# A change to a kernel

A Trainium2 kernel in raw Bass. Each change is traced through the code before it is run; then its result is given, and at the end why.

## The inputs

The reference program's inputs, by name, type and shape:

~~~text
x: float32 [16, 128, 128]
ctx_1024: float32 [16, 128, 128]
L0_xattn_w_q: float32 [128, 128]
L0_xattn_b_q: float32 [128]
L0_xattn_w_k: float32 [128, 128]
L0_xattn_b_k: float32 [128]
L0_xattn_w_v: float32 [128, 128]
L0_xattn_b_v: float32 [128]
L0_xattn_w_out: float32 [128, 128]
L0_xattn_b_out: float32 [128]
L0_ffn_router_w: float32 [16, 128]
L0_ffn_router_b: float32 [16]
L0_ffn_expert_w: float32 [16, 128, 128]
L1_xattn_gamma_x: float32 [128]
L1_xattn_beta_x: float32 [128]
L1_xattn_gamma_l: float32 [128]
L1_xattn_beta_l: float32 [128]
L1_xattn_Wq: float32 [128, 512]
L1_xattn_Wkv: float32 [128, 1024]
L1_xattn_Wo: float32 [512, 128]
L1_ffn_Wqkv: float32 [6, 128, 3072]
L1_ffn_q_scale: float32 [6, 64]
L1_ffn_k_scale: float32 [6, 64]
L1_ffn_Wo: float32 [6, 1024, 128]
L1_ffn_ln_g: float32 [6, 128]
L1_ffn_ln_b: float32 [6, 128]
L1_ffn_W1: float32 [6, 128, 682]
L1_ffn_b1: float32 [6, 682]
L1_ffn_W2: float32 [6, 341, 128]
L1_ffn_b2: float32 [6, 128]
~~~

## The kernel

This version passes the check below. Parts that the changes do not touch are left out, as marked.

~~~python
from contextlib import ExitStack
import concourse.bass as bass
from concourse import mybir
F32 = mybir.dt.float32
BF16 = mybir.dt.bfloat16
F32R = mybir.dt.float32r
ALU = mybir.AluOpType
ACT = mybir.ActivationFunctionType
AX = mybir.AxisListType
B, S, D = 16, 128, 128
HALF = D // 2
UNITS = 4 * B
UNROLL = 8
# ... lines 14 to 19 stand in the diff
LAYERS, L_HEADS, L_DIM, WINDOW = 6, 16, 64, 32
L_INNER = L_HEADS * L_DIM
W_CHUNKS = 3 * L_INNER // 512
BAND = 2 * WINDOW
WINDOWS = S // WINDOW
PIECES = ((0, 1), (2, 3, 4), (5,))
FF = int(D * 4 * 2 / 3)
CHUNKS = [(c, min(128, FF - c)) for c in range(0, FF, 128)]
QK_SCALE = 8.0
MASKED = -1e30
K_IDENT, K_SHIFT, K_COS, K_SIN, K_COST, K_SINT, K_HEAD = 0, 128, 256, 384, 512, 640, 768
K_ALL = K_HEAD + A_HEADS
class Pipeline:
    def __init__(self, eng, stages, units, unroll, per_batch):
        self.eng, self.stages, self.units, self.unroll, self.per_batch = eng, stages, units, unroll, per_batch
        self.depth = max(skew for skew, _ in stages)
        assert self.depth <= unroll and units % unroll == 0 and unroll % per_batch == 0
    def slot(self, first_unit, first_batch, c):
        for skew, fn in self.stages:
            k = c - skew
            if isinstance(first_unit, int) and not 0 <= first_unit + k < self.units:
                continue
            fn(first_unit + k, first_batch + k // self.per_batch, k % self.unroll)
    def start(self, *slots):
        for c in slots:
            self.slot(0, 0, c)
    def steady(self):
        with self.eng.Fori(1, self.units // self.unroll) as i:
            for c in range(self.unroll):
                self.slot(i * self.unroll, i * (self.unroll // self.per_batch), c)
    def finish(self, *slots):
        for c in slots:
            self.slot(self.units, self.units // self.per_batch, c)
def drive(eng, stages, units, unroll, per_batch):
    pipe = Pipeline(eng, stages, units, unroll, per_batch)
    pipe.start(*range(unroll))
    pipe.steady()
    pipe.finish(*range(pipe.depth))
def build(nc, t, out):
    with ExitStack() as ctx:
        def sb(name, shape, dt=F32):
            return ctx.enter_context(nc.sbuf_tensor(name, shape, dt))
        def sem(name):
            return ctx.enter_context(nc.semaphore(name))
        def upto(before, n):
            return before + (max(n, 0) if isinstance(n, int) else n) + CREDIT
        bank = ctx.enter_context(nc.psum_tensor("bank", [128, 8, 512], F32))
        X = sb("X", [128, B, D])
# ... lines 68 to 73 left out
        ident = const[:, K_IDENT:K_IDENT + 128]
# ... lines 75 to 77 left out
        head_of = const[:, K_HEAD:K_HEAD + A_HEADS]
# ... lines 79 to 83 left out
        prob = sb("prob", [128, 2, 512])
        probT = sb("probT", [128, 2, 512])
        peak = sb("peak", [128, 2, 4])
        rsum = sb("rsum", [128, 2, 4])
# ... lines 88 to 91 left out
        n1 = sb("n1", [128, 2, D])
        n2 = sb("n2", [128, 2, D])
        nx = sb("nx", [128, 2, D])
        xs_part = sb("xs_part", [128, 2, 2, 128], F32R)
        w_high = sb("w_high", [128, 3 * L_INNER], F32R)
        w_low = sb("w_low", [128, 3 * L_INNER], F32R)
        l_sq = sb("l_sq", [128, 512])
        l_qkT = sb("l_qkT", [128, 2, 512])
        l_oT = sb("l_oT", [128, 2, 8, 128])
        wa_raw = l_sq[:].rearrange("p (k n) -> p k n", n=D)
        waT = sb("waT", [128, 4, D])
        a_bq = sb("a_bq", [128, 1])
        a_bk = sb("a_bk", [128, 1])
        a_bv = sb("a_bv", [128, D])
# ... lines 106 to 112 stand in the diff
                               for k in range(4))
        a_v = sb("a_v", [128, 2, A_HEADS, A_DIM + 1])
        a_y = sb("a_y", [128, 2, D])
        rw_raw = sb("rw_raw", [EXPERTS, D])
        rwT = sb("rwT", [128, EXPERTS])
        rb = sb("rb", [128, EXPERTS])
        m_st = sb("m_st", [128, B, 6])
        m_mv = sb("m_mv", [128, B, 2])
        m_rs = sb("m_rs", [128, B])
        m_xT = sb("m_xT", [128, B, 128])
# ... lines 123 to 172 left out
        ld_const, ld_x, ld_ctx, ld_a = (sem(n) for n in ("ld_const", "ld_x", "ld_ctx", "ld_a"))
        ld_m, ld_c, ld_sc, ld_raw, ld_lw, ld_fw = (sem(n) for n in ("ld_m", "ld_c", "ld_sc", "ld_raw", "ld_lw", "ld_fw"))
        preset = sem("preset")
# ... lines 176 to 188 left out
        a = stage_sems("a_", core + "stats ln_stat pool_ln ln_rstd n_done x_turned xT_done proj qk_done v_done "
                 "km_done o_turned oT_done out_done biased res_done")
        m = stage_sems("m_", "stats ln_stat pool_ln ln_rstd n_done turned xT_done logits shifted exp_done g_chain "
# ... lines 192 to 195 left out
        l = stage_sems("l_", core.replace("sub_done ", "") + "w_high_done w_split "
                 "x_turned x_high_done x_split qk_proj v_proj rot_done sq_done ss_done floored logged guessed newton rn_done "
                 "add_done qk_done qk_turned qkT_done v_done o_turned oT_done out_done res_done")
        f = stage_sems("f_", "xs stats stat pool_st rstd n_done turned nT_done hidden gelu_done h_done out_mm yb_done "
                 "y_done")
        block = ctx.enter_context(nc.Block())
        def apart(eng):
            eng.sem_inc(passed[eng.engine], 1)
# ... lines 204 to 206 left out
        def _(sp):
            sp.dma_start(const[:], t["const"]).then_inc(ld_const, 16)
            sp.dma_start(X[:], t["x"].rearrange("b s d -> s b d")).then_inc(ld_x, 16)
            for k, n in enumerate(("w_q", "w_k", "w_v", "w_out")):
                sp.dma_start(wa_raw[:, k, :], t["L0_xattn_" + n]).then_inc(ld_a, 16)
            sp.dma_start(CTX, t["ctx_1024"].rearrange("b s d -> s b d")).then_inc(ld_ctx, 16)
            for dst, n in ((a_bq, "b_q"), (a_bk, "b_k")):
                sp.dma_start(dst[:], t["L0_xattn_" + n].rearrange("(p a) -> p a", a=1)).then_inc(ld_a, 16)
            for dst, n in ((a_bv, "b_v"), (a_bo, "b_out")):
                sp.dma_start(dst[:], t["L0_xattn_" + n].partition_broadcast(128)).then_inc(ld_a, 16)
# ... lines 217 to 222 left out
            heads = "p (h s n) -> p h s n"
# ... lines 224 to 228 left out
            for w in range(WINDOWS):
                first = max(w - 1, 0) * WINDOW
                rows = slice(w * WINDOW, (w + 1) * WINDOW)
                for p in range(2):
                    sp.dma_start(l_mask[rows, p * BAND:(p + 1) * BAND],
                                 t["const_bf"][rows, 128 + first:128 + first + BAND]).then_inc(ld_c, 16)
# ... lines 235 to 244 left out
            def load_projections(ly, *pieces):
                for piece in pieces:
                    at = slice(512 * piece, 512 * piece + 512)
                    sp.dma_start(l_raw[:, at], layer("Wqkv", ly)[:, at]).then_inc(ld_raw, 16)
# ... lines 249 to 277 left out
            def next_x(ly, b, k):
                sp.wait_ge(l["x_turned"], upto(ly * B, b + 1))
                apart(sp)
                take_x(ly, b + 2, k)
            def serve_layer(ly, last):
# ... lines 283 to 304 left out
                if not last:
                    sp.wait_ge(l["out_done"], upto(0, (ly + 1) * B))
                    apart(sp)
                    load_output(ly + 1)
                    sp.wait_ge(f["y_done"], upto(0, ly * 4 + 1))
                    apart(sp)
# ... lines 311 to 321 left out
            for g in range(4):
                sp.wait_ge(summed, g + 1)
                sp.dma_start(out[4 * g:4 * g + 4].rearrange("b s d -> s b d"), X[:, 4 * g:4 * g + 4]).then_inc(stored, 16)
# ... lines 325 to 327 left out
        def _(pool):
            pool.memset(minus_half[:], -0.5)
            pool.memset(a_v[:, :, :, A_DIM:], 1.0)
# ... lines 331 to 334 left out
            pool.memset(xin[0:1, :, HALF:], 0.0).then_inc(preset, 1)
            pool.wait_ge(preset, 1)
            def rstd(dst, var, chain, n, done):
                apart(pool)
                pool.tensor_scalar(dst, var, LN_EPS, None, ALU.add).then_inc(chain, 1)
                pool.wait_ge(chain, upto(0, n + 1))
                pool.tensor_tensor(dst, dst, minus_half[:, 0:dst.shape[1]], ALU.pow).then_inc(done, 1)
            def a_rstd(u, b, j):
                if j % 4 == 0:
                    pool.wait_ge(a["ln_stat"], upto(0, b + 1))
                    rstd(ln_rs[:, 0:1], ln_mv[:, 0, 1:2], a["pool_ln"], b, a["ln_rstd"])
            def a_mask_k(u, b, j):
# ... lines 347 to 356 stand in the diff
                pool.wait_ge(m["ln_stat"], upto(0, g + 1))
                pool.tensor_scalar(m_rs[:, q], m_mv[:, q, 1], LN_EPS, None, ALU.add).then_inc(m["pool_ln"], 1)
                pool.wait_ge(m["pool_ln"], upto(0, g + 1))
                pool.tensor_tensor(m_rs[:, q], m_rs[:, q], minus_half[:, 0:4], ALU.pow).then_inc(m["ln_rstd"], 1)
            def m_sum(u, b, j):
                mix = m_mix[:, j].rearrange("p e n -> p (e n)")
                pool.wait_ge(m["mixed"], upto(0, b + 1))
                pool.tensor_tensor(mix[:, 0:4 * D], mix[:, 0:4 * D], mix[:, 4 * D:], ALU.add)\
                    .then_inc(m["sum_chain"], 1)
                pool.wait_ge(m["sum_chain"], upto(0, b * 2 + 1))
                pool.tensor_tensor(mix[:, 0:2 * D], mix[:, 0:2 * D], mix[:, 2 * D:4 * D], ALU.add)\
                    .then_inc(m["sum_chain"], 1)
                pool.wait_ge(m["sum_chain"], upto(0, b * 2 + 2))
                pool.wait_ge(m["res_done"], upto(0, b - 1))
                pool.tensor_tensor(m_acc[:, j], mix[:, 0:D], mix[:, D:2 * D], ALU.add).then_inc(m["summed"], 1)
            drive(pool, [(1, m_sum)], B, 2, 1)
            pool.wait_ge(ld_sc, 32)
            pool.tensor_scalar(l_sc[:, :, 0], l_sc[:, :, 0], QK_SCALE, None, ALU.mult).then_inc(scaled_q, 1)
            pool.wait_ge(scaled_q, 1)
            for k, at in enumerate((K_COS, K_SIN)):
                base = const[:, at:at + 2 * L_DIM]
                if k == 0:
                    v = l_sc[:]
                    ins = pool.tensor_tensor(
                        l_tab[:, :, 0].rearrange("p l q n -> p l (q n)"), v.rearrange("p l q n -> p l (q n)"),
                        base[:, None, :].broadcast_to([128, LAYERS, 2 * L_DIM]), ALU.mult)
                else:
                    for q in range(2):
                        ins = pool.tensor_tensor(
# ... lines 386 to 388 left out
                            .broadcast_to([128, LAYERS, 2, L_DIM // 2]), ALU.mult)
# ... lines 390 to 402 left out
            second = Pipeline(pool, [(0, c_rstd), (1, c_rstd2), (7, y_rstd)], UNITS, UNROLL, 4)
            second.start(*range(UNROLL))
            second.steady()
            def attention(ly):
                ub = ly * UNITS
                def l_add(u, b, j):
# ... lines 409 to 411 left out
                    pool.tensor_tensor(l_qk[:, k], l_rot[:, k, 0], l_rot[:, k, 1], ALU.add).then_inc(l["add_done"], 1)
                def l_norm(u, b, j):
# ... lines 414 to 416 left out
                    pool.tensor_tensor(t, l_s[:, k], y, ALU.mult).then_inc(l["newton"], 1)
                    pool.wait_ge(l["newton"], upto(3 * ub, 3 * u + 1))
                    pool.tensor_tensor(t, t, y, ALU.mult).then_inc(l["newton"], 1)
                    pool.wait_ge(l["newton"], upto(3 * ub, 3 * u + 2))
                    apart(pool)
                    pool.tensor_scalar(t, t, -0.5, 1.5, ALU.mult, ALU.add).then_inc(l["newton"], 1)
                    pool.wait_ge(l["newton"], upto(3 * ub, 3 * u + 3))
                    pool.tensor_tensor(l_rn[:, k], t, y, ALU.mult).then_inc(l["rn_done"], 1)
                def l_scale(u, b, j):
# ... lines 426 to 429 left out
                    pool.tensor_tensor(v, v, l_rn[:, k, :, None].broadcast_to([128, 8, L_DIM]),
                                       ALU.mult).then_inc(l["qk_done"], 1)
                return Pipeline(pool, [(4, l_norm), (3, l_add), (4, l_scale)], UNITS, UNROLL, 4)
            def feed_forward(ly, *groups):
                fb = ly * 4
                for g in groups:
                    yg = Y[:, 4 * g:4 * g + 4, :]
                    pool.wait_ge(f["stat"], upto(0, fb + g + 1))
                    apart(pool)
                    pool.tensor_scalar(f_rs[:], f_mv[:, :, 1], LN_EPS, None, ALU.add).then_inc(f["pool_st"], 1)
# ... lines 440 to 442 left out
                    pool.tensor_tensor(yg, yg, f_b2[:, None, :].broadcast_to([128, 4, D]),
                                       ALU.add).then_inc(f["yb_done"], 1)
# ... lines 445 to 449 left out
            def out_of_feed_forward(ly, nxt):
                feed_forward(ly, 1, 2, 3)
                if nxt is not None:
                    nxt.start(*range(UNROLL))
# ... lines 454 to 457 left out
            first.start(*range(2, UNROLL))
# ... lines 459 to 464 left out
        def _(pe):
            def turn(s, base, u, j):
                pe.wait_ge(s["exp_done"], upto(base, u + 1))
                pe.wait_ge(s["probT_done"], upto(base, u))
                for h in range(4):
                    ins = pe.transpose(bank[:, 5, h * 128:(h + 1) * 128], prob[:, j % 2, h * 128:(h + 1) * 128],
                                       ident)
                ins.then_inc(s["turned"], 1)
            pe.wait_ge(ld_const, 16)
            pe.wait_ge(ld_a, 16 * 8)
            for k in range(4):
                pe.transpose(bank[:, 2, k * 128:(k + 1) * 128], wa_raw[:, k, :], ident)
            pe.wait_ge(ld_m, 48)
            pe.transpose(bank[:, 1, 0:EXPERTS], rw_raw[:], ident[0:EXPERTS, 0:EXPERTS]).then_inc(w_turned, 1)
            pe.wait_ge(w_copied, 1)
            pe.wait_ge(preset, 1)
            def a_turn_x(u, b, j):
                if j % 4 == 0:
# ... lines 483 to 490 stand in the diff
                    pe.wait_ge(a["xT_done"], upto(0, b + 1))
                    pe.wait_ge(a["qk_done"], upto(0, b))
# ... lines 493 to 527 stand in the diff
                    ins = pe.matmul(bank[:, 0, b * EXPERTS:(b + 1) * EXPERTS], m_xT[:, b], rwT[:], start=True,
                                    stop=True)
                ins.then_inc(m["logits"], 1)
            for g in range(4):
                pe.wait_ge(m["n_done"], upto(0, g + 1))
                pe.wait_ge(m["xT_done"], upto(0, g - 1))
                for n in range(4):
                    ins = pe.transpose(bank[:, 1 + g % 2, n * 128:(n + 1) * 128], m_n[:, g % 2, n], ident)
                ins.then_inc(m["turned"], 1)
                if g > 0:
# ... lines 538 to 552 left out
            drive(pe, [(0, m_experts)], B, 2, 1)
            pe.wait_ge(ld_c, 16 * (10 + 2 * WINDOWS))
            def c_turn_x(u, b, j):
                if j % 4 == 0:
# ... lines 557 to 559 left out
                    pe.transpose(bank[:, 2, 0:128], nx[:, k], ident)
                    pe.transpose(bank[:, 2, 128:256], n2[:, k], ident).then_inc(c["x_turned"], 1)
# ... lines 562 to 568 left out
            def c_project(u, b, j):
                k, p = j // 4, j % 4
                w = slice(128 * p, 128 * p + 128)
# ... lines 572 to 578 left out
            def c_scores(u, b, j):
                pe.wait_ge(c["evac_done"], upto(0, u + 1))
                pe.wait_ge(c["rope_done"], upto(0, u + 1))
                pe.wait_ge(c["sub_done"], upto(0, u))
# ... lines 583 to 585 left out
                ins.then_inc(c["s_done"], 1)
            def c_pv(u, b, j):
                pe.wait_ge(c["probT_done"], upto(0, u + 1))
                pe.wait_ge(c["v_done"], upto(0, b * 2 + 2))
                pe.wait_ge(c["o_done"], upto(0, u))
# ... lines 591 to 597 left out
            def c_turn_o(u, b, j):
                pe.wait_ge(c["o_done"], upto(0, u + 1))
                pe.wait_ge(c["oT_done"], upto(0, u))
                pe.wait_ge(c["res_done"], upto(0, b))
                pe.transpose(bank[:, 7, 0:128], o[:, j % 2, 0:128], ident).then_inc(c["o_turned"], 1)
# ... lines 603 to 612 left out
            def attention(ly):
                ub, bb = ly * UNITS, ly * B
                def issued(mine, other, r):
                    at = [fn for _, fn in stages]
# ... lines 617 to 620 left out
                def values_read(mine, b, r):
                    v, x = (issued(mine, fn, r) for fn in (l_project_v, l_turn_x))
                    pe.wait_ge(l["v_done"], upto(ub, no_more(4 * b + v, UNITS)))
                    pe.wait_ge(l["x_split"], upto(bb, no_more(b + (x + 3) // 4, B)))
                def results_read(mine, b, r):
                    pv, turned = (issued(mine, fn, r) for fn in (l_pv, l_turn_o))
                    pe.wait_ge(l["o_done"], upto(ub, no_more(4 * b + pv, UNITS)))
                    pe.wait_ge(l["oT_done"], upto(ub, no_more(4 * b + turned, UNITS)))
                def l_turn_x(u, b, j):
                    if j % 4 == 0:
                        pe.wait_ge(ld_xin[j // 4], (ly * B + b - j // 4) * 16 + 32)
                        values_read(l_turn_x, b, 0)
                        pe.transpose(bank[:, 1, 256:384], xin[:, j // 4], ident).then_inc(l["x_turned"], 1)
# ... lines 634 to 651 left out
                def l_turn_qk(u, b, j):
                    pe.wait_ge(l["qk_done"], upto(ub, u + 1))
# ... lines 654 to 658 left out
                def l_turn(u, b, j):
                    pe.wait_ge(l["exp_done"], upto(ub, u + 1))
                    pe.wait_ge(l["probT_done"], upto(ub, u))
                    pe.wait_ge(l["o_done"], upto(ub, u))
# ... lines 663 to 665 left out
                    ins.then_inc(l["turned"], 1)
                def l_scores(u, b, j):
                    pe.wait_ge(l["qkT_done"], upto(ub, u + 1))
                    pe.wait_ge(l["exp_done"], upto(ub, u))
# ... lines 670 to 672 left out
                    for p in range(2):
                        for w in range(WINDOWS):
                            keys = 256 + 128 * p + max(w - 1, 0) * WINDOW
                            queries = 128 * p + w * WINDOW
                            for r in range(2):
                                rows = slice(64 * r, 64 * r + 64)
# ... lines 679 to 682 left out
                    ins.then_inc(l["s_done"], 1)
                def l_pv(u, b, j):
# ... lines 685 to 690 left out
                    values = ((l_v[:, k, 0], l_v[:, k, 0], l_v2[:, k], l_v3[:, k]),
                              (l_v3[:, k], l_v3[:, k], l_v2[:, k], l_v[:, k, 1]))
                    for r in range(2):
                        for w in range(WINDOWS):
                            for p in range(2):
                                rows = slice(64 * p, 64 * p + 64)
                                at = 256 + (L_DIM + 1) * r
# ... lines 698 to 702 left out
                def l_turn_o(u, b, j):
                    pe.wait_ge(l["o_done"], upto(ub, u + 1))
# ... lines 705 to 709 left out
                def l_output(u, b, j):
                    g = j % 4
                    pe.wait_ge(l["oT_done"], upto(ub, u + 1))
                    pe.wait_ge(l["res_done"], upto(bb, b))
# ... lines 714 to 720 left out
            def feed_forward(ly):
                fb, ub = ly * 4, ly * UNITS
                def f_shift(g):
                    v = bank[:, 1, :].rearrange("p (a n) -> p a n", a=4)
                    yg = Y[:, 4 * g:4 * g + 4, :]
                    pe.wait_ge(l["res_done"], upto(0, ly * B + 4 * g + 4))
                    if g == 0:
                        pe.wait_ge(l["v_done"], upto(ub, UNITS))
# ... lines 729 to 732 left out
                def f_turn(g):
                    pe.wait_ge(f["n_done"], upto(0, fb + g + 1))
                    if g == 0:
                        pe.wait_ge(l["qkT_done"], upto(ub, UNITS))
# ... lines 737 to 739 left out
                    ins.then_inc(f["turned"], 1)
                def f_hidden(g, k):
# ... lines 742 to 745 left out
                    if i == 0:
                        pe.wait_ge(l["exp_done"], upto(ub, UNITS))
                    if i == 1:
                        pe.wait_ge(l["probT_done"], upto(ub, UNITS))
                        pe.wait_ge(l["o_done"], upto(ub, UNITS))
                        pe.wait_ge(l["oT_done"], upto(ub, UNITS))
                    at = 3 + i % 2 * 2
# ... lines 753 to 755 left out
                def f_out(g):
                    pe.wait_ge(f["h_done"], upto(0, ly * 12 + 3 * g + 3))
                    if g == 0:
                        pe.wait_ge(l["res_done"], upto(0, (ly + 1) * B))
# ... lines 760 to 815 left out
            pe.wait_ge(c["evac_done"], upto(0, UNITS))
# ... lines 817 to 820 left out
            pe.wait_ge(c["oT_done"], upto(0, UNITS))
            pe.wait_ge(c["res_done"], upto(0, B))
            pe.wait_ge(ld_lw, 16)
            first.start(*range(3, UNROLL))
# ... lines 825 to 830 left out
        def _(act):
            def exp(s, base, u, j, scale):
                act.wait_ge(s["sub_done"], upto(base, u + 1))
                act.wait_ge(s["turned"], upto(base, u - 1))
                act.activation(prob[:, j % 2, :], sm[:, j % 2, :], ACT.Exp, scale=scale).then_inc(s["exp_done"], 1)
            def copy_prob(s, base, u, j):
                act.wait_ge(s["turned"], upto(base, u + 1))
                act.wait_ge(s["pv_done"], upto(base, u - 1))
                act.activation(probT[:, j % 2, :], bank[:, 5, :], ACT.Copy).then_inc(s["probT_done"], 1)
            for s in stage_all:
                act.sem_inc(s, CREDIT)
            act.wait_ge(w_turned, 1)
            act.activation(waT[:].rearrange("p a n -> p (a n)"), bank[:, 2, :], ACT.Copy)
            act.activation(rwT[:], bank[:, 1, 0:EXPERTS], ACT.Copy).then_inc(w_copied, 1)
            def a_copy_x(u, b, j):
# ... lines 846 to 852 stand in the diff
                    k = j // 4
# ... lines 854 to 860 stand in the diff
                if j % 4 == 3:
# ... lines 862 to 870 stand in the diff
                   .then_inc(m["xT_done"], 1)
            act.wait_ge(m["xT_done"], upto(0, 4))
            def m_copy_x(u, b, j):
                act.wait_ge(m["high_done"], upto(0, b - 1))
                act.activation(m_x[:, j], one(m_xT, b), ACT.Copy).then_inc(m["x_copied"], 1)
            def m_scale(u, b, j):
                act.wait_ge(m["g_copied"], upto(0, b + 1))
                act.wait_ge(m["low_done"], upto(0, b + 1))
                act.wait_ge(m["summed"], upto(0, b - 1))
                for e in range(EXPERTS // 2):
                    y = bank[:, 4 * j + e // 4, e % 4 * D:(e % 4 + 1) * D]
                    if e == 0:
                        ins = act.activation(m_mix[:, j, e], y, ACT.Identity, bias=m_g[:, j, EXPERTS:],
                                             scale=m_g[:, j, e:e + 1])
                    else:
                        ins = act.activation(m_mix[:, j, e], y, ACT.Copy, scale=m_g[:, j, e:e + 1])
                ins.then_inc(m["scaled"], 1)
            def m_exp(u, b, j):
                if isinstance(b, int) and b == 0:
                    act.wait_ge(m["shifted"], upto(0, 1))
                    act.activation(m_e[:].rearrange("p b e -> p (b e)"), m_lg[:].rearrange("p b e -> p (b e)"), ACT.Exp)\
                       .then_inc(m["exp_done"], 1)
            drive(act, [(0, m_copy_x), (0, m_exp), (1, m_scale)], B, 2, 1)
            act.wait_ge(ld_c, 16 * (10 + 2 * WINDOWS))
            def c_copy_x(u, b, j):
                if j % 4 == 0:
                    k = j // 4
                    act.wait_ge(c["x_turned"], upto(0, b + 1))
                    act.wait_ge(c["qk_proj"], upto(0, u - 4))
                    act.wait_ge(c["v_proj"], upto(0, b * 2 - 2))
                    for tile in range(2):
                        ins = act.activation(c_kvT[:, k, tile], bank[:, 2, tile * 128:(tile + 1) * 128], ACT.Identity,
                                             bias=c_g[:, 2 * tile + 1:2 * tile + 2],
                                             scale=c_g[:, 2 * tile:2 * tile + 1])
                    ins.then_inc(c["kvT_done"], 1)
            def c_copy_v(u, b, j):
                tile = j % 4
                if tile < 2:
                    act.wait_ge(c["v_proj"], upto(0, b * 2 + tile + 1))
                    act.wait_ge(c["pv_done"], upto(0, u - tile - 4))
                    act.activation(c_v[:, j // 4, tile, :, 0:C_DIM],
                                   bank[:, 1, :].rearrange("p (h n) -> p h n", n=C_DIM), ACT.Copy)\
                       .then_inc(c["v_done"], 1)
            def c_copy_qk(u, b, j):
                act.wait_ge(c["qk_proj"], upto(0, u + 1))
                act.wait_ge(c["rot_done"], upto(0, u + 1))
                act.wait_ge(c["s_done"], upto(0, u - 1))
                act.activation(c_q[:, j % 2], bank[:, 0, 0:128], ACT.Copy, scale=C_DIM ** -0.5)
                act.activation(c_k[:, j % 2, 128:256], bank[:, 0, 256:384], ACT.Copy).then_inc(c["evac_done"], 1)
            def c_copy_o(u, b, j):
                act.wait_ge(c["o_turned"], upto(0, u + 1))
                act.wait_ge(c["out_done"], upto(0, b))
                act.activation(c_oT[:, j // 4, j % 4], bank[:, 7, 0:128], ACT.Copy).then_inc(c["oT_done"], 1)
# ... lines 924 to 928 left out
            def attention(ly):
                ub, bb = ly * UNITS, ly * B
                def l_copy_x(u, b, j):
                    if j % 4 == 0:
                        act.wait_ge(l["x_turned"], upto(bb, b + 1))
# ... lines 934 to 936 left out
                def l_exp(u, b, j):
                    k = j % 2
                    act.wait_ge(l["peaked"], upto(ub, u + 1))
                    act.wait_ge(l["turned"], upto(ub, u - 1))
                    for r in range(2):
                        for p in range(2):
                            n = 2 * r + p
                            ins = act.activation(prob[:, k, n * BAND:(n + 1) * BAND],
                                                 bank[:, 3 + r, p * BAND:(p + 1) * BAND], ACT.Exp,
                                                 bias=peak[:, k, n:n + 1])
                    ins.then_inc(l["exp_done"], 1)
                def l_copy_prob(u, b, j):
                    act.wait_ge(l["turned"], upto(ub, u + 1))
                    act.wait_ge(l["pv_done"], upto(ub, u - 1))
                    act.activation(probT[:, j % 2, 0:256], bank[:, 5, 0:256], ACT.Copy).then_inc(l["probT_done"], 1)
# ... lines 952 to 966 left out
                def l_guess(u, b, j):
                    k = j % 2
                    act.wait_ge(l["logged"], upto(ub, u + 1))
                    act.activation(l_y[:, k], l_y[:, k], ACT.Exp, scale=-0.5).then_inc(l["guessed"], 1)
                def l_copy_qk(u, b, j):
                    act.wait_ge(l["qk_turned"], upto(ub, u + 1))
                    act.wait_ge(l["s_done"], upto(ub, u - 1))
                    act.activation(l_qkT[:, j % 2], bank[:, 2, :], ACT.Copy).then_inc(l["qkT_done"], 1)
                def l_copy_o(u, b, j):
# ... lines 976 to 978 left out
                    act.activation(l_oT[:, j // 4, 2 * g:2 * g + 2].rearrange("p a n -> p (a n)"),
                                   bank[:, 6, 0:256], ACT.Copy).then_inc(l["oT_done"], 1)
                return Pipeline(act, [(3, l_log), (2, l_copy_v), (3, l_guess), (7, l_copy_o), (6, l_copy_prob), (1, l_copy_x), (4, l_copy_qk), (5, l_exp), (1, l_square)], UNITS, UNROLL, 4)
            def feed_forward(ly):
                fb = ly * 4
                def f_copy_n(g):
                    act.wait_ge(f["turned"], upto(0, fb + g + 1))
                    act.wait_ge(f["hidden"], upto(ly * 12, 3 * (g - 1)))
                    act.activation(f_nT[:, g % 2], bank[:, 2, :], ACT.Identity, bias=f_g[:, 1:2],
                                   scale=f_g[:, 0:1]).then_inc(f["nT_done"], 1)
                def f_gelu(g, k):
# ... lines 990 to 993 left out
                    act.activation(f_ge[0:n, i % 2], bank[0:n, 3 + i % 2 * 2, :], ACT.Gelu,
                                   bias=f_b1[0:n, 1, k:k + 1]).then_inc(f["gelu_done"], 1)
# ... lines 996 to 1006 left out
            def out_of_feed_forward(ly, nxt):
                copy_n, gelu = feed_forward(ly)
                for g in range(4):
# ... lines 1010 to 1019 left out
                    if g < 3 and nxt is not None:
                        act.wait_ge(ld_raw, (ly + 2) * (16 * W_CHUNKS))
                        act.wait_ge(l["v_proj"], upto(0, (ly + 1) * UNITS))
# ... lines 1023 to 1029 left out
            def high_weights(ly, piece):
                at = slice(512 * piece, 512 * piece + 512)
                act.activation(w_high[:, at], l_raw[:, at], ACT.Copy).then_inc(l["w_high_done"], 1)
# ... lines 1033 to 1044 left out
            first.start(*range(3, UNROLL))
# ... lines 1046 to 1051 left out
        def _(dve):
            def normalise(dst, src, k, done):
                dve.tensor_scalar(dst, src, ln_mv[:, k, 0:1], ln_rs[:, k:k + 1], ALU.subtract, ALU.mult)\
                   .then_inc(done, 1)
            def find_peaks(s, base, u, j, scores, blocks):
                dve.wait_ge(s["s_done"], upto(base, u + 1))
                dve.tensor_reduce(peak[:, j % 2, 0:blocks], scores, AX.X, ALU.max).then_inc(s["peaked"], 1)
            def subtract_peaks(s, base, u, j, scores):
                k, (_, p, q, w) = j % 2, scores.shape
                dve.wait_ge(s["exp_done"], upto(base, u - 1))
                dve.wait_ge(s["peaked"], upto(base, u + 1))
                peaks = peak[:, k, 0:p * q].rearrange("p (a b) -> p a b", a=p)[:, :, :, None]
                dve.tensor_tensor(sm[:, k, 0:p * q * w].rearrange("p (a b n) -> p a b n", a=p, b=q), scores,
                                  peaks.broadcast_to([128, p, q, w]), ALU.subtract).then_inc(s["sub_done"], 1)
            def shift_scores(s, base, u, j, scores, blocks):
                find_peaks(s, base, u, j, scores, blocks)
                subtract_peaks(s, base, u, j, scores)
            def invert_sums(s, base, u, j, heads, width):
                ov = bank[:, 6, 0:heads * (width + 1)].rearrange("p (h n) -> p h n", h=heads)
                dve.wait_ge(s["pv_done"], upto(base, u + 1))
                dve.reciprocal(rsum[:, j % 2, 0:heads], ov[:, :, width]).then_inc(s["rsum_done"], 1)
# ... lines 1073 to 1080 stand in the diff
            dve.wait_ge(preset, 1)
            def a_stats(u, b, j):
                if j % 4 == 0:
                    dve.wait_ge(a["x_turned"], upto(0, b - 1))
                    dve.tensor_scalar(nx[:, j // 4], one(CTX, b), 1.0, None, ALU.mult)
                    dve.bn_stats(ln_st[:, 0], one(X, b)).then_inc(a["stats"], 1)
                    dve.wait_ge(a["stats"], upto(0, b + 1))
                    apart(dve)
                    dve.bn_aggr(ln_mv[:, 0], ln_st[:, 0]).then_inc(a["ln_stat"], 1)
            def a_norm(u, b, j):
                if j % 4 == 0:
                    dve.wait_ge(a["ln_rstd"], upto(0, b + 1))
# ... lines 1093 to 1115 stand in the diff
                    dve.wait_ge(a["out_done"], upto(0, b + 1))
# ... lines 1117 to 1124 stand in the diff
            def m_stats(g):
                dve.wait_ge(a["res_done"], upto(0, 4 * g + 4))
                for b in range(4 * g, 4 * g + 4):
                    ins = dve.bn_stats(m_st[:, b], X[:, b])
                ins.then_inc(m["stats"], 1)
                dve.wait_ge(m["stats"], upto(0, g + 1))
                for b in range(4 * g, 4 * g + 4):
                    ins = dve.bn_aggr(m_mv[:, b], m_st[:, b])
                ins.then_inc(m["ln_stat"], 1)
            def m_norm(g):
                dve.wait_ge(m["ln_rstd"], upto(0, g + 1))
                dve.wait_ge(m["turned"], upto(0, g - 1))
                for b in range(4 * g, 4 * g + 4):
                    ins = dve.tensor_scalar(m_n[:, g % 2, b % 4], X[:, b], m_mv[:, b, 0:1], m_rs[:, b:b + 1],
                                            ALU.subtract, ALU.mult)
                ins.then_inc(m["n_done"], 1)
            opening.finish(0, 1)
            m_stats(0)
            opening.finish(2, 3)
            m_stats(1)
            opening.finish(4)
            m_norm(0)
            opening.finish(5)
            m_stats(2)
            opening.finish(6)
            m_norm(1)
            opening.finish(7)
# ... lines 1152 to 1159 left out
            def each(row):
                return m_row[:, row, :, None].broadcast_to([128, B, EXPERTS])
# ... lines 1162 to 1165 left out
            link(dve.tensor_tensor(m_lg[:], bank[:, 0, 0:B * EXPERTS].rearrange("p (b e) -> p b e", e=EXPERTS),
                                   rb[:, None, :].broadcast_to([128, B, EXPERTS]), ALU.add))
            link(dve.tensor_reduce(m_row[:, peaks], m_lg[:], AX.X, ALU.max))
            dve.tensor_tensor(m_lg[:], m_lg[:], each(peaks), ALU.subtract).then_inc(m["shifted"], 1)
            dve.wait_ge(m["exp_done"], upto(0, 1))
            link(dve.tensor_reduce(m_row[:, total], m_e[:], AX.X, ALU.add))
            link(dve.reciprocal(m_row[:, inverse], m_row[:, total]))
            link(dve.tensor_tensor(p, m_e[:], each(inverse), ALU.mult))
# ... lines 1174 to 1189 left out
            dve.tensor_tensor(gates, m_sel[:], each(inverse), ALU.mult).then_inc(m["gate_done"], 1)
            dve.wait_ge(m["gate_done"], upto(0, 1))
            def m_copy_gates(u, b, j):
                dve.wait_ge(m["scaled"], upto(0, b - 1))
                dve.wait_ge(m["mixed"], upto(0, b - 1))
                dve.tensor_scalar(m_g[:, j], one(m_gate, b), 1.0, None, ALU.mult).then_inc(m["g_copied"], 1)
# ... lines 1196 to 1204 left out
            def m_residual(u, b, j):
                dve.wait_ge(m["summed"], upto(0, b + 1))
                dve.tensor_tensor(one(X, b), one(X, b), m_acc[:, j], ALU.add).then_inc(m["res_done"], 1)
            drive(dve, [(0, m_copy_gates), (1, m_mix_in), (2, m_residual)], B, 2, 1)
            dve.wait_ge(m["res_done"], upto(0, B))
# ... lines 1210 to 1218 left out
            def c_norm(u, b, j):
                if j % 4 == 0:
                    k = j // 4
                    dve.wait_ge(c["x_turned"], upto(0, b - 1))
# ... lines 1223 to 1227 left out
                    dve.bn_stats(ln_st[:, 2], n1[:, k]).then_inc(c["stats2"], 1)
# ... lines 1229 to 1235 left out
            def c_rotate(u, b, j):
# ... lines 1237 to 1239 left out
                dve.tensor_tensor(c_r[:, k, 1], bank[:, 0, 384:512], sin_t, ALU.mult).then_inc(c["rot_done"], 1)
                dve.wait_ge(c["rot_done"], upto(0, u + 1))
                dve.wait_ge(c["s_done"], upto(0, u - 1))
                dve.tensor_tensor(c_k[:, k, 0:128], c_r[:, k, 0], c_r[:, k, 1], ALU.add).then_inc(c["rope_done"], 1)
# ... lines 1244 to 1249 left out
            def c_residual(u, b, j):
                if j % 4 == 3:
                    k = j // 4
                    dve.wait_ge(c["out_done"], upto(0, b + 1))
                    dve.tensor_tensor(one(X, b), one(X, b), bank[:, 7, 128:256], ALU.add).then_inc(c["res_done"], 1)
                    dve.wait_ge(c["res_done"], upto(0, b + 1))
                    dve.tensor_scalar(c_x[:, k], one(X, b), 1.0, None, ALU.mult).then_inc(c["y_copied"], 1)
# ... lines 1257 to 1269 left out
            def attention(ly):
# ... lines 1271 to 1279 left out
                def l_rotate(u, b, j):
# ... lines 1281 to 1283 left out
                    shape = [128, 2, 4, L_DIM]
# ... lines 1285 to 1287 left out
                    shape = [128, 2, 4, 2, L_DIM // 2]
                    dve.tensor_tensor(
# ... lines 1290 to 1292 left out
                        ALU.mult).then_inc(l["rot_done"], 1)
# ... lines 1294 to 1300 left out
                def l_peaks(u, b, j):
                    dve.wait_ge(l["s_done"], upto(ub, u + 1))
                    dve.wait_ge(l["exp_done"], upto(ub, u - 1))
                    dve.tensor_reduce(peak[:, j % 2, 0:4], scores,
                                      AX.X, ALU.max, negate=True).then_inc(l["peaked"], 1)
                def l_floor(u, b, j):
                    dve.wait_ge(l["ss_done"], upto(ub, u + 1))
                    dve.wait_ge(l["rn_done"], upto(ub, u - 1))
                    dve.tensor_reduce(l_s[:, j % 2], l_ss[:, j % 2], AX.X, ALU.max).then_inc(l["floored"], 1)
                def l_divide(u, b, j):
                    ov = bank[:, 5:7, 256:256 + 2 * (L_DIM + 1)].rearrange("p a (r n) -> p a r n", r=2)
                    sums = rsum[:, j % 2, 0:4].rearrange("p (a r) -> p a r", a=2)
                    dve.wait_ge(l["o_turned"], upto(ub, u - 1))
                    dve.wait_ge(l["pv_done"], upto(ub, u + 1))
                    dve.reciprocal(sums, ov[:, :, :, L_DIM]).then_inc(l["rsum_done"], 1)
                    dve.wait_ge(l["rsum_done"], upto(ub, u + 1))
                    dve.tensor_tensor(o[:, j % 2].rearrange("p (a r n) -> p a r n", a=2, r=2)[:, ::-1],
                                      ov[:, :, :, 0:L_DIM],
                                      sums[:, :, :, None].broadcast_to([128, 2, 2, L_DIM]), ALU.mult)\
                       .then_inc(l["o_done"], 1)
                def l_residual(u, b, j):
                    if j % 4 == 3:
                        dve.wait_ge(l["out_done"], upto(bb, b + 1))
                        dve.tensor_tensor(one(Y, b), one(Y, b), bank[:, 7, 256:384], ALU.add).then_inc(l["res_done"], 1)
                return Pipeline(dve, [(1, l_split_x), (5, l_peaks), (2, l_sum_squares), (6, l_divide), (2, l_floor), (7, l_residual), (1, l_rotate)],
                                UNITS, UNROLL, 4)
            def feed_forward(ly):
# ... lines 1328 to 1340 left out
                def f_norm(g):
                    v = bank[:, 1, :].rearrange("p (a n) -> p a n", a=4)
                    dve.wait_ge(f["rstd"], upto(0, fb + g + 1))
                    dve.wait_ge(f["turned"], upto(0, fb + g))
# ... lines 1345 to 1348 left out
                def f_gated(g, k):
# ... lines 1350 to 1353 left out
                    dve.scalar_tensor_tensor(f_h[0:n, g % 2, k], bank[0:n, 4 + i % 2 * 2, :], f_b1[0:n, 0, k:k + 1],
                                             f_ge[0:n, i % 2], ALU.add, ALU.mult).then_inc(f["h_done"], 1)
                def f_residual(g):
# ... lines 1357 to 1359 left out
                    dve.tensor_tensor(yg, yg, bank[:, 7, :], ALU.add).then_inc(f["y_done"], 1)
# ... lines 1361 to 1407 left out
            def add_up(g):
                s = slice(4 * g, 4 * g + 4)
                dve.wait_ge(f["y_done"], upto(0, (LAYERS - 1) * 4 + g + 1))
                dve.tensor_tensor(X[:, s, :], X[:, s, :], Y[:, s, :], ALU.add).then_inc(summed, 1)
            def low_weights(ly, piece):
                at = slice(512 * piece, 512 * piece + 512)
# ... lines 1414 to 1440 left out
def constants():
# ... lines 1442 to 1453 left out
    scale = base[None, :] ** ((t - S // 2) / f(WINDOW // 2))[:, None]
    scale = np.concatenate([scale, scale], -1)
# ... lines 1456 to 1482 left out
~~~

## The check

Each version is built for the chip and then run in the instruction-level simulator with its race detector on. The run must end, and the outputs must be finite and agree with the reference within bounds. A version can fail by a data race, a semaphore race, a deadlock, NaN or inf, wrong values, a read of memory that it has not written, or a refusal by the build. The simulator fills memory that was never written with NaN and refuses most reads of bytes that still belong to an earlier tile.

## Change 1, to the kernel above

~~~diff
--- before.py
+++ after.py
@@ -14,6 +14,7 @@
 LN_EPS = 1e-5
 CREDIT = 1
 A_HEADS, A_DIM = 16, 8
+A_BANK = (3, 1)
 EXPERTS, TOP_K, MOE_EPS = 16, 6, 1e-10
 C_HEADS, C_DIM = 8, 64
 C_INNER = C_HEADS * C_DIM
@@ -106,7 +107,8 @@
         a_bo = sb("a_bo", [128, D])
         xcT = sb("xcT", [128, 2, 2, 128])
         stash = sb("stash", [128, 2 * 2 * 4 * 2 * (L_DIM + 1)])
-        a_km = stash[:, 0:1024].rearrange("p (k h n) -> p k h n", k=2, h=4)
+        a_km = stash[:, 0:512].rearrange("p (k h n) -> p k h n", k=2, h=2)
+        a_pair = stash[:, 512:520]
         l_v2, l_v3 = (stash[:, 1040 * k:1040 * (k + 1)].rearrange("p (b u r n) -> p b u r n", b=2, u=4, r=2)
                       for k in range(2))
         a_q, a_k, a_o, a_oT = (stash[:, 1040 + 256 * k:1296 + 256 * k].rearrange("p (k n) -> p k n", k=2)
@@ -347,10 +349,15 @@
                 g = j % 4
                 pool.wait_ge(a["qk_done"], upto(0, b + 1))
                 pool.wait_ge(a["s_done"], upto(0, u - 1))
-                pool.tensor_tensor(a_km[:, j % 2], a_k[:, j // 4, None, :].broadcast_to([128, 4, 128]),
-                                   head_of[:, 4 * g:4 * g + 4, None].broadcast_to([128, 4, 128]),
+                pool.tensor_tensor(a_km[:, j % 2], a_k[:, j // 4, None, :].broadcast_to([128, 2, 128]),
+                                   a_pair[:, 2 * g:2 * g + 2, None].broadcast_to([128, 2, 128]),
                                    ALU.mult).then_inc(a["km_done"], 1)
             pool.wait_ge(ld_const, 16)
+            pool.tensor_tensor(a_pair, head_of[:, 0:8], head_of[:, 8:16], ALU.add)
+            pool.wait_ge(ld_a, 16 * 8)
+            apart(pool)
+            pool.tensor_scalar(a_bq[:], a_bq[:], A_DIM ** -0.5, None, ALU.mult).then_inc(preset, 1)
+            pool.wait_ge(preset, 2)
             drive(pool, [(3, a_mask_k), (0, a_rstd)], UNITS, UNROLL, 4)
             for g in range(4):
                 q = slice(4 * g, 4 * g + 4)
@@ -483,8 +490,9 @@
                     k = j // 4
                     pe.wait_ge(a["n_done"], upto(0, b + 1))
                     pe.wait_ge(a["xT_done"], upto(0, b))
-                    pe.transpose(bank[:, 2, 0:128], n1[:, k], ident)
-                    pe.transpose(bank[:, 2, 128:256], nx[:, k], ident).then_inc(a["x_turned"], 1)
+                    pe.wait_ge(a["res_done"], upto(0, b - 1))
+                    pe.transpose(bank[:, 7, 256:384], n1[:, k], ident)
+                    pe.transpose(bank[:, 7, 384:512], nx[:, k], ident).then_inc(a["x_turned"], 1)
             def a_project(u, b, j):
                 if j % 4 == 0:
                     k = j // 4
@@ -493,35 +501,42 @@
                     pe.wait_ge(a["v_done"], upto(0, b))
                     pe.matmul(bank[:, 0, 0:128], waT[:, 0], xcT[:, k, 0], start=True, stop=True)
                     pe.matmul(bank[:, 0, 128:256], waT[:, 1], xcT[:, k, 1], start=True, stop=True)
-                    pe.matmul(bank[:, 1, 0:128], xcT[:, k, 1], waT[:, 2], start=True, stop=True)\
+                    pe.matmul(bank[:, 0, 256:384], xcT[:, k, 1], waT[:, 2], start=True, stop=True)\
                       .then_inc(a["proj"], 1)
             def a_scores(u, b, j):
                 pe.wait_ge(a["km_done"], upto(0, u + 1))
                 pe.wait_ge(a["qk_done"], upto(0, b + 1))
-                pe.wait_ge(a["sub_done"], upto(0, u - 1))
-                pe.matmul(bank[:, 3 + j % 2, :], a_q[:, j // 4], a_km[:, j % 2].rearrange("p h n -> p (h n)"),
-                          start=True, stop=True).then_inc(a["s_done"], 1)
+                pe.wait_ge(a["exp_done"], upto(0, u - 1))
+                apart(pe)
+                for r in range(2):
+                    rows = slice(64 * r, 64 * r + 64)
+                    ins = pe.matmul(bank[:, A_BANK[j % 2] + r, 0:256], a_q[rows, j // 4],
+                                    a_km[rows, j % 2].rearrange("p h n -> p (h n)"), start=True, stop=True)
+                ins.then_inc(a["s_done"], 1)
             def a_pv(u, b, j):
                 pe.wait_ge(a["probT_done"], upto(0, u + 1))
                 pe.wait_ge(a["v_done"], upto(0, b + 1))
                 pe.wait_ge(a["o_done"], upto(0, u))
-                for h in range(4):
+                for n in range(4):
                     w = A_DIM + 1
-                    ins = pe.matmul(bank[:, 6, h * w:(h + 1) * w], probT[:, j % 2, h * 128:(h + 1) * 128],
-                                    a_v[:, j // 4, j % 4 * 4 + h, :], start=True, stop=True)
+                    ins = pe.matmul(bank[:, 6, n * w:(n + 1) * w], probT[:, j % 2, n * 128:(n + 1) * 128],
+                                    a_v[:, j // 4, 8 * (n // 2) + 2 * (j % 4) + n % 2, :], start=True, stop=True)
                 ins.then_inc(a["pv_done"], 1)
             def a_turn_o(u, b, j):
                 if j % 4 == 3:
+                    ahead = X_AHEAD if not isinstance(b, int) else min(X_AHEAD, B - b)
                     pe.wait_ge(a["o_done"], upto(0, u + 1))
                     pe.wait_ge(a["res_done"], upto(0, b))
+                    pe.wait_ge(a["xT_done"], upto(0, b + ahead))
                     pe.transpose(bank[:, 7, 0:128], a_o[:, j // 4], ident).then_inc(a["o_turned"], 1)
             def a_output(u, b, j):
                 if j % 4 == 3:
                     pe.wait_ge(a["oT_done"], upto(0, b + 1))
                     pe.matmul(bank[:, 7, 128:256], a_oT[:, j // 4], waT[:, 3], start=True, stop=True)\
                       .then_inc(a["out_done"], 1)
-            drive(pe, [(2, a_turn_x), (6, lambda u, b, j: turn(a, 0, u, j)), (4, a_scores), (8, a_turn_o), (7, a_pv),
-                       (8, a_output), (2, a_project)], UNITS, UNROLL, 4)
+            X_AHEAD = 3
+            drive(pe, [(7, a_turn_o), (5, lambda u, b, j: turn(a, 0, u, j)), (3, a_scores), (7, a_output), (6, a_pv),
+                       (1, a_project), (0, a_turn_x)], UNITS, UNROLL, 4)
             def m_logits(g):
                 pe.wait_ge(m["xT_done"], upto(0, g + 1))
                 for b in range(4 * g, 4 * g + 4):
@@ -846,7 +861,7 @@
                 if j % 4 == 0:
                     act.wait_ge(a["x_turned"], upto(0, b + 1))
                     act.wait_ge(a["proj"], upto(0, b - 1))
-                    act.activation(xcT[:, j // 4].rearrange("p a n -> p (a n)"), bank[:, 2, 0:256], ACT.Copy)\
+                    act.activation(xcT[:, j // 4].rearrange("p a n -> p (a n)"), bank[:, 7, 256:512], ACT.Copy)\
                        .then_inc(a["xT_done"], 1)
             def a_copy_qk(u, b, j):
                 if j % 4 == 0:
@@ -854,7 +869,7 @@
                     act.wait_ge(a["proj"], upto(0, b + 1))
                     act.wait_ge(a["s_done"], upto(0, u - 4))
                     act.wait_ge(a["km_done"], upto(0, u - 4))
-                    act.activation(a_q[:, k], bank[:, 0, 0:128], ACT.Identity, bias=a_bq[:])
+                    act.activation(a_q[:, k], bank[:, 0, 0:128], ACT.Identity, bias=a_bq[:], scale=A_DIM ** -0.5)
                     act.activation(a_k[:, k], bank[:, 0, 128:256], ACT.Identity, bias=a_bk[:])\
                        .then_inc(a["qk_done"], 1)
             def a_copy_o(u, b, j):
@@ -862,9 +877,18 @@
                     act.wait_ge(a["o_turned"], upto(0, b + 1))
                     act.wait_ge(a["out_done"], upto(0, b))
                     act.activation(a_oT[:, j // 4], bank[:, 7, 0:128], ACT.Copy).then_inc(a["oT_done"], 1)
+            def a_exp(u, b, j):
+                act.wait_ge(a["peaked"], upto(0, u + 1))
+                act.wait_ge(a["turned"], upto(0, u - 1))
+                for n in range(4):
+                    ins = act.activation(prob[:, j % 2, n * 128:(n + 1) * 128],
+                                         bank[:, A_BANK[j % 2] + n // 2, n % 2 * 128:(n % 2 + 1) * 128], ACT.Exp,
+                                         bias=peak[:, j % 2, n:n + 1])
+                ins.then_inc(a["exp_done"], 1)
             act.wait_ge(ld_a, 16 * 8)
-            drive(act, [(3, a_copy_qk), (2, a_copy_x), (5, lambda u, b, j: exp(a, 0, u, j, A_DIM ** -0.5)),
-                        (6, lambda u, b, j: copy_prob(a, 0, u, j)), (8, a_copy_o)], UNITS, UNROLL, 4)
+            act.wait_ge(preset, 2)
+            drive(act, [(3, a_copy_qk), (6, lambda u, b, j: copy_prob(a, 0, u, j)), (4, a_exp), (7, a_copy_o),
+                        (1, a_copy_x)], UNITS, UNROLL, 4)
             for g in range(4):
                 act.wait_ge(m["turned"], upto(0, g + 1))
                 act.activation(m_xT[:, 4 * g:4 * g + 4].rearrange("p a n -> p (a n)"), bank[:, 1 + g % 2, :], ACT.Copy)\
@@ -1073,8 +1097,10 @@
             def divide(s, base, u, j, heads, width, dst):
                 ov = bank[:, 6, 0:heads * (width + 1)].rearrange("p (h n) -> p h n", h=heads)
                 dve.wait_ge(s["rsum_done"], upto(base, u + 1))
-                dve.tensor_tensor(dst, ov[:, :, 0:width], rsum[:, j % 2, 0:heads, None]
-                                  .broadcast_to([128, heads, width]), ALU.mult).then_inc(s["o_done"], 1)
+                values, sums = ov[:, :, 0:width], rsum[:, j % 2, 0:heads, None].broadcast_to([128, heads, width])
+                if len(dst.shape) == 4:
+                    values, sums = (x.rearrange("p (r h) n -> p r h n", r=2) for x in (values, sums))
+                dve.tensor_tensor(dst, values, sums, ALU.mult).then_inc(s["o_done"], 1)
             dve.wait_ge(ld_x, 16)
             dve.wait_ge(ld_ctx, 16)
             dve.wait_ge(ld_a, 16 * 8)
@@ -1093,23 +1119,24 @@
                     normalise(n1[:, j // 4], one(X, b), 0, a["n_done"])
             def a_values(u, b, j):
                 if j % 4 == 0:
-                    dve.wait_ge(a["proj"], upto(0, b + 1))
+                    dve.wait_ge(a["qk_done"], upto(0, b + 1))
                     dve.wait_ge(a["pv_done"], upto(0, u - 4))
                     dve.tensor_tensor(a_v[:, j // 4, :, 0:A_DIM],
-                                      bank[:, 1, 0:128].rearrange("p (h n) -> p h n", n=A_DIM),
+                                      bank[:, 0, 256:384].rearrange("p (h n) -> p h n", n=A_DIM),
                                       a_bv[:].rearrange("p (h n) -> p h n", n=A_DIM), ALU.add).then_inc(a["v_done"], 1)
             def a_peaks(u, b, j):
-                find_peaks(a, 0, u, j, bank[:, 3 + j % 2, :].rearrange("p (a b n) -> p a b n", a=1, b=4), 4)
-            def a_invert(u, b, j):
-                invert_sums(a, 0, u, j, 4, A_DIM)
-            def a_shift(u, b, j):
-                subtract_peaks(a, 0, u, j, bank[:, 3 + j % 2, :].rearrange("p (a b n) -> p a b n", a=1, b=4))
+                dve.wait_ge(a["s_done"], upto(0, u + 1))
+                dve.wait_ge(a["exp_done"], upto(0, u - 1))
+                at = A_BANK[j % 2]
+                dve.tensor_reduce(peak[:, j % 2, 0:4], bank[:, at:at + 2, 0:256].rearrange("p a (b n) -> p a b n", b=2),
+                                  AX.X, ALU.max, negate=True).then_inc(a["peaked"], 1)
             def a_divide(u, b, j):
                 g = j % 4
                 if g == 0:
                     dve.wait_ge(a["o_turned"], upto(0, b - 1))
+                invert_sums(a, 0, u, j, 4, A_DIM)
                 divide(a, 0, u, j, 4, A_DIM,
-                       a_o[:, j // 4, 32 * g:32 * g + 32].rearrange("p (h n) -> p h n", n=A_DIM))
+                       a_o[:, j // 4].rearrange("p (r h n) -> p r h n", r=2, n=A_DIM)[:, :, 2 * g:2 * g + 2])
             def a_residual(u, b, j):
                 if j % 4 == 3:
                     k = j // 4
@@ -1117,8 +1144,8 @@
                     dve.tensor_tensor(a_y[:, k], bank[:, 7, 128:256], a_bo[:], ALU.add).then_inc(a["biased"], 1)
                     dve.wait_ge(a["biased"], upto(0, b + 1))
                     dve.tensor_tensor(one(X, b), one(X, b), a_y[:, k], ALU.add).then_inc(a["res_done"], 1)
-            opening = Pipeline(dve, [(0, a_stats), (1, a_norm), (4, a_peaks), (7, a_invert), (4, a_shift), (7, a_divide),
-                                     (3, a_values), (8, a_residual)], UNITS, UNROLL, 4)
+            opening = Pipeline(dve, [(0, a_stats), (4, a_peaks), (8, a_residual), (7, a_divide), (0, a_norm),
+                                     (5, a_values)], UNITS, UNROLL, 4)
             opening.start(*range(UNROLL))
             opening.steady()
             dve.wait_ge(ld_m, 48)
~~~

### Trace

1. The hunks in order.
- `A_BANK = (3, 1)`: the first score bank for even and odd slots.
- `a_km` shrinks to `stash[:, 0:512]` (2 slots of 2x128); `a_pair` is new at `stash[:, 512:520]`.
- Pool: `a_mask_k` uses `a_pair`; a preamble writes `a_pair`, scales `a_bq` and raises `preset` to 2.
- PE `a_turn_x`: output moves from bank 2 to bank 7, columns 256:512, with a new wait on `a["res_done"]`.
- PE: values projection moves to bank 0, 256:384; scores become two K=64 matmuls in two banks; `a_pv` head order changes; `a_turn_o` gets an `xT_done` wait with `X_AHEAD = 3`; stage skews change.
- ACT: `xcT` source is bank 7, `a_q` is scaled, new `a_exp`, `preset` wait, new skews.
- DVE: `divide` accepts a 4-D `dst`, `a_values` reads bank 0, `a_peaks` negates, invert and divide merge, new skews.

2. Pool preamble. Who writes `a_pair` before its first read? `pool.tensor_tensor(a_pair, head_of[:, 0:8], head_of[:, 8:16], ALU.add)` follows `pool.wait_ge(ld_const, 16)`. The next Pool instruction scales `a_bq` with `.then_inc(preset, 1)`, and `pool.wait_ge(preset, 2)` follows. Each Q7 core takes its share of N+1 only after its share of N, as the Trainium skill's GPSIMD page says, and the increment needs all eight cores done, so `preset` at 2 covers `a_pair` too. `a_bq` is loaded by then: `ld_a` gets 4 + 2 + 2 = 8 DMAs of 16, matching `16 * 8`. ACT reads the scaled bias only after `act.wait_ge(preset, 2)`. The waiters on `preset` at 1 can be met only by the first increment, because Pool issues the second after its own wait for 1. This closes.

3. Do the masked keys select the right heads? Group g takes `a_pair` columns 2g and 2g+1, which cover heads 2g, 2g+1 and 8+2g, 9+2g. With 8 channels a head, heads 0 to 7 lie in rows 0:64 and heads 8 to 15 in rows 64:128. Matmul r contracts rows 64r:64r+64, so it gives heads 8r+2g and 8r+2g+1. `a_pv` reads `8 * (n // 2) + 2 * (j % 4) + n % 2`, which agrees. `a_o` viewed as `p (r h n)` with `2 * g:2 * g + 2` stores the same heads. The scale is on both `a_q` and its bias, so the exp needs none. Values are consistent.

4. Score banks. Even slots use banks 3 and 4, odd slots 1 and 2. The two row tiles write different banks, as the skill requires of different row tiles. `pe.wait_ge(a["exp_done"], upto(0, u - 1))` holds unit u until unit u-2, the earlier user of those banks, has been read by ACT; `a_exp` waits `peaked`, so DVE has finished there too. Banks 1 and 2 held the turned weights, and `pe.wait_ge(w_copied, 1)` precedes the drive. This closes.

5. Bank 0. `a_values` now waits `qk_done` at b+1, so DVE reads after ACT has left the bank, and `a_project` waits for `v_done` and `qk_done` at b. This closes as well.

6. Bank 7 now has three PE writers, two ACT readers and a DVE reader. The new PE wait in `a_turn_x` is `pe.wait_ge(a["res_done"], upto(0, b - 1))`. Does that count exist when PE reaches it? `upto` returns n + 1, and ACT gives each stage semaphore its one credit with `act.sem_inc(s, CREDIT)`. `a_stats` confirms the convention: after its own increment for batch b it waits `upto(0, b + 1)`. So the wait for b means that the residuals of batches 0 to b-2 are complete.

7. PE's issue order by slot. The stage list is `(7, a_turn_o)`, `(5, turn)`, `(3, a_scores)`, `(7, a_output)`, `(6, a_pv)`, `(1, a_project)`, `(0, a_turn_x)`. `slot` sets k = c - skew.
- `a_turn_x` works at k = 4b, so at slot c = 4b.
- `a_turn_o` and `a_output` work at k = 4b+3, so at slot c = 4b+10.
Batch 0's output is issued at slot 10, batch 1's at 14. `a_turn_x` for batches 0, 1, 2 and 3 is issued at slots 0, 4, 8 and 12.

8. First trips. In `start(*range(8))`, batch 0 waits `upto(0, -1)`: max gives 0, plus 1 is 1, met by the credit. Batch 1 waits `upto(0, 0)` = 1, also met. `a_turn_o` at slot 7 has k = 0, whose j % 4 is 0, so no output is issued in the prologue.

9. First steady trip, i = 1, c = 0. `first_unit` is 8 and `first_batch` is 2, so `a_turn_x` runs with b = 2 and j = 0. It waits for `res_done` of at least (2 - 1) + 1 = 2. The semaphore holds the credit, 1. Who raises it to 2? Only `a_residual` for batch 0, `.then_inc(a["res_done"], 1)`, which first waits `dve.wait_ge(a["out_done"], upto(0, b + 1))`, that is 2.

10. Who raises `out_done` to 2? Only PE's `a_output` for batch 0, `.then_inc(a["out_done"], 1)`. In the steady trip it stands at c = 2: k = 2 - 7 = -5, -5 % 8 = 3, batch 2 + (-5 // 4) = 0. That is two slots after the blocked c = 0, in the same PE stream, which cannot pass the wait. The cycle is PE `a_turn_x`(2) -> DVE `a_residual`(0) -> PE `a_output`(0) -> PE `a_turn_x`(2).

11. Could the skews be misread? The other new wait checks them: `a_turn_o` for batch b waits `xT_done` up to b + 3, so batches up to b+2 must be turned first. Slot 4(b+2) = 4b+8 precedes 4b+10, so this wait is reachable and places `a_turn_x`(2) ahead of `a_turn_o`(0). The `res_done` wait demands the reverse. The two waits contradict each other for every b from 2 on.

12. Could another increment rescue it? `m["res_done"]`, `c["res_done"]` and `l["res_done"]` are other semaphores. The printed code increments `a["res_done"]` only in `a_residual` and by the credit. No schedule of the other engines supplies the missing 1.

13. Does anything fail before slot 8? The prologue's accesses are covered by steps 2 to 5. In bank 7, `a_turn_x`(1) waits `xT_done` at 1, so ACT has left columns 256:512, and no output is in the bank yet. The operands are legal: partition starts 0 and 64 for K=64, no Pool operand in PSUM, fp32 PSUM writes. The 4-D rearranges in `divide` split 4 into 2 by 2. `X_AHEAD` is assigned before `drive` calls the function.

14. Weighing: the wait on `res_done` in `a_turn_x` is one batch too strict for the new skews, and PE blocks for ever at batch 2 on every schedule. No race or refusal was found earlier. The forecast is a deadlock in the first steady trip of the opening attention.

Verdict before the run: it deadlocks (chance of passing: 3 in 100).

### Result

The version deadlocked.

~~~text
DeadlockException: Deadlock detected!
simulate(): machine quiescent with 9 timeline(s) still parked — deadlock:
  Core 0: DVE waits for PE, PE waits for DVE.
  The program has branches, so an instruction said to be still to come may never run.
  Core 0: DVE is stuck at I-8293 (EventSemaphore, just before kernel.py:1131): a_s_done (Sem127) is 7 and must be >= 8. PE I-2088 (Matmult, kernel.py:513) adds 1 on each pass of its loop, and PE is stuck in that loop at I-2103; 10 more instructions would add to it.
  Core 0: PE is stuck at I-2103 (Matmult, kernel.py:494): a_res_done (Sem151) is 1 and must be >= 2. DVE I-8307 (TensorTensor, kernel.py:1146) would add 1, but comes 9 instructions after I-8293, where DVE is stuck; 3 more instructions would add to it.
  Core 0: PL is stuck at I-815 (EventSemaphore, just before kernel.py:352): a_qk_done (Sem144) is 3 and must be >= 4. ACT I-6371 (Activation, kernel.py:873) would add 1, but comes 13 instructions after I-6351, where ACT is stuck; 1 more instruction would add to it.
  Core 0: ACT is stuck at I-6351 (EventSemaphore, just before kernel.py:864): a_x_turned (Sem141) is 3 and must be >= 4. PE I-2104 (Matmult, kernel.py:495) would add 1, but comes 1 instruction after I-2103, where PE is stuck; 1 more instruction would add to it.
  Core 0: SP is stuck at I-87 (EventSemaphore, just before kernel.py:250): m_high_done (Sem167) is 1 and must be >= 17. PE I-2440 (Matmult, kernel.py:563) would add 1, but come
~~~

## Trying a fix

Step 10 found it: PE I-2103 holds `a_res_done` at 1, needing 2, while DVE I-8293 needs `a_s_done` 8, unit 6's scores at slot 9. At slot 4b only outputs through batch b-3 (slot 4b-2) are issued, so the repair must wait on b-2.

~~~diff
--- before.py
+++ after.py
@@ -491,5 +491,5 @@
                     pe.wait_ge(a["n_done"], upto(0, b + 1))
                     pe.wait_ge(a["xT_done"], upto(0, b))
-                    pe.wait_ge(a["res_done"], upto(0, b - 1))
+                    pe.wait_ge(a["res_done"], upto(0, b - 2))
                     pe.transpose(bank[:, 7, 256:384], n1[:, k], ident)
                     pe.transpose(bank[:, 7, 384:512], nx[:, k], ident).then_inc(a["x_turned"], 1)
~~~

`a_turn_x` of batch 2 now passes on the credit, and batch 3 at slot 12 waits for the residual of batch 0, whose output stands at slot 10. No later output is in bank 7 by then, and `a_turn_o` of batch b-2 at slot 4b+2 waits until ACT has copied batch b, so the bank stays guarded. The remaining risk is a race or ordering fault past slot 8 that the deadlock hid; the printed waits show none. Chance of passing: 91 in 100.

The patched version passed the check.

The run confirms that the opening attention and the rest of the kernel end with correct values and no race; the patched version was not run on a chip. The patch cures the fault: `a_turn_x` still waits for every output that PE has issued into bank 7 before it, and the skews, `X_AHEAD = 3` and the shared bank all stay. It gives up no part of the change. The other hunks were not tested alone.

## Why change 1 failed

The rule comes from the code: a wait cannot be met by an increment that depends on later instructions of the same stream. Before the change the turned inputs went to bank 2, apart from the outputs in bank 7, so `a_turn_x` needed no wait on `res_done`. A chip would hang too (not run); the Trainium skill's page on debugging hangs lists an unsatisfiable set of semaphore waits as a cause.

The trace in hindsight. Steps 9 and 10 decided it, and they hold. DVE was met first at `a_peaks` for unit 6, a second path of the same cycle that the trace did not name: the scores of that unit also stand behind the blocked wait in PE's stream. Step 3 rests on the layout of the head constants, which is left out. The patched version, which differs only in this wait, settles for the check the operand and order questions of steps 2 to 5 and 13.

To carry over. When a change moves a stage or adds a wait on a later stage's result, compute the slot of each in the same engine's stream, and within one slot its place in the stage list, for the first batch whose wait exceeds the credit; the wait may name only results whose inputs that stream has already issued.
